# A change to a kernel

A Trainium2 kernel in raw Bass. Each change is traced through the code before it is run; then its result is given, and at the end why.

## The inputs

From the reference program:

~~~python
kernel_name = 'mk_vit_tower_cls_d1_tok_img768_r4_34ed23'
~~~

The reference program's inputs, by name, type and shape:

~~~text
x: float32 [16, 128, 128, 3]
cls_tok: float32 [1, 1, 192]
L0_tok_W: float32 [768, 192]
L0_tok_b: float32 [192]
L0_attn_Wq: float32 [12, 192, 16]
L0_attn_Wk: float32 [12, 192, 16]
L0_attn_Wv: float32 [12, 192, 16]
L0_attn_bq: float32 [12, 16]
L0_attn_bk: float32 [12, 16]
L0_attn_bv: float32 [12, 16]
L0_attn_Wo: float32 [192, 192]
L0_attn_bo: float32 [192]
L0_ffn_slot_params: float32 [192, 8, 4]
L0_ffn_scale: float32 []
L0_ffn_W_down: float32 [8, 192, 24]
L0_ffn_b_down: float32 [8, 24]
L0_ffn_W_up: float32 [8, 24, 192]
L0_ffn_b_up: float32 [8, 192]
~~~

## The kernel

This version passes the check below. Parts that the changes do not touch are left out, as marked.

~~~python
from contextlib import ExitStack
import concourse.bass as bass
from concourse import mybir
F32 = mybir.dt.float32
BF16 = mybir.dt.bfloat16
ALU = mybir.AluOpType
ACT = mybir.ActivationFunctionType
AX = mybir.AxisListType
B, NPATCH, D, PIX = 16, 64, 192, 768
HEADS, HD = 12, 16
TOK = NPATCH + 1
EXPERTS, SLOTS, HID = 8, 4, 24
NS = EXPERTS * SLOTS
PAIRS = B // 2
KC = 2
DC = D // KC
PC = PIX // 128
# ... lines 18 to 23 left out
GROUPS = B // 4
EARLY_IMAGES = B - 4
# ... lines 26 to 29 left out
MASKED = -1e30
# ... lines 31 to 41 left out
def vit_tower_kernel(nc, xt, wtok, pack_a, pack_b, pack_c, out_tok, out_cls):
    with ExitStack() as ctx:
        def sb(name, shape, dt=F32):
            return ctx.enter_context(nc.sbuf_tensor(name, shape, dt))
        def sem(name):
            return ctx.enter_context(nc.semaphore(name))
        ident = sb("ident", [128, 128])
        ident_b = sb("ident_b", [128, 128], BF16)
        causal = sb("causal", [128, HC, TOK], BF16)
        slot_mask = sb("slot_mask", [64, 129], BF16)
        head_mask = sb("head_mask", [DC, HC])
        cls_head_mask = sb("cls_head_mask", [HEADS, HP, VW])
        cls_row_mask = sb("cls_row_mask", [128, GROUPS, B])
        powers = sb("powers", [128, 3])
        halves = sb("halves", [DC, KC, SLOTS])
        wt = sb("wt", [128, PC, D])
        pa = sb("pa", [128, width(FIELDS_A)])
        pb = sb("pb", [DC, width(FIELDS_B)])
# ... lines 60 to 65 left out
        cls_in, b_tok, b_o, b_v = field("cls"), field("btok"), field("bo"), field("bv")
# ... lines 67 to 76 left out
        slot_ss = sb("slot_ss", [DC, KC, SLOTS])
# ... lines 78 to 81 left out
        h_tok = sb("h_tok", [128, D])
# ... lines 83 to 86 left out
        ln1_t = sb("ln1_t", [DC, KC, 2, TOK])
# ... lines 88 to 98 left out
        ctx_n = sb("ctx_n", [128, D])
        ctx_t = sb("ctx_t", [DC, KC, 128])
        ln2_bn = sb("ln2_bn", [128, 6])
# ... lines 102 to 107 stand in the diff
        c_sum = sb("c_sum", [128, 1])
        c_inv = sb("c_inv", [128, 1])
        comb = sb("comb", [128, 2, 2, NS])
# ... lines 111 to 114 left out
        disp = sb("disp", [64, 129])
        disp_t = sb("disp_t", [128, 64])
        disp_cls = sb("disp_cls", [64, 64])
        h_all = sb("h_all", [128, PAIRS, D])
        comb_t = sb("comb_t", [128, PAIRS, 128])
# ... lines 120 to 124 left out
        c_rstd = sb("c_rstd", [64, 2])
        cls_ln = sb("cls_ln", [64, D])
        cls_ln_t = sb("cls_ln_t", [DC, KC, 64])
        cls_v = sb("cls_v", [64, D])
        cls_v_heads = sb("cls_v_heads", [HEADS, HP, VW])
        cls_v_t = sb("cls_v_t", [DC, KC, 64])
# ... lines 131 to 133 left out
        c2_s = sb("c2_s", [64, 7])
        cls_xn = sb("cls_xn", [64, D])
        cls_xn_t = sb("cls_xn_t", [DC, KC, 64])
# ... lines 137 to 145 left out
        bank = [ctx.enter_context(nc.psum_tensor(f"bank{i}", [128, 512], F32)) for i in (4, 5, 6, 7)]
        s_ps = ctx.enter_context(nc.psum_tensor("s_ps", [128, KC, 512], F32))
        pt_ps = ctx.enter_context(nc.psum_tensor("pt_ps", [128, 2, 512], F32))
# ... lines 149 to 158 stand in the diff
        idle_ready, cls_values, cls_bo, cls_xn_col, slot_inv_ready = (sem(n) for n in (
            "idle_ready", "cls_values", "cls_bo", "cls_xn_col", "slot_inv_ready"))
        (tok_done, ln1t_done, qk_done, v_done, s_done, pta_done, ptb_done, pv_done, ot_done, wo_done, xnt_done,
         ll_done, dc_done, xx_done) = (sem(n) for n in (
             "tok_done", "ln1t_done", "qk_done", "v_done", "s_done", "pta_done", "ptb_done", "pv_done", "ot_done",
             "wo_done", "xnt_done", "ll_done", "dc_done", "xx_done"))
        (h_ready, hbo_ready, ln1_step, ln1t_ready, q_ready, k_ready, km_act_ready, km_dve_ready, v_ready, smax_ready, ssub_ready,
         probs_ready, pta_ready, ptb_ready, pinv_ready, ctx_ready, ctxt_ready, h1_ready, ln2_step, xnt_ready,
         cmax_ready, cexp_ready, cinv_ready, comb_ready, dmax_ready, dexp_ready, dinv_ready, disp_ready,
         dcls_ready, dispt_ready, combt_ready, slots_ready) = (sem(n) for n in (
# ... lines 169 to 174 left out
        passed = sem("passed")
        hid_done, hid_ready, ys_done, ys_ready, y_done, y_ready, yc_done, yc_ready, out_sp, out_act = (sem(n) for n in (
            "hid_done", "hid_ready", "ys_done", "ys_ready", "y_done", "y_ready", "yc_done", "yc_ready",
# ... lines 178 to 184 stand in the diff
                 + [f"norm2_{i}" for i in range(1, LN2_STEPS)]
                 + "xn xn_turned xn_t logits max exp inv comb comb_turned comb_t".split())
        CLS = {name: i + 1 for i, name in enumerate(names)}
        def has(eng, s, n):
            if not isinstance(n, int) or n > 0:
                eng.wait_ge(s, n)
        def settled(eng):
            eng.sem_inc(passed, 1)
        def capped(n):
            return min(n, PAIRS) if isinstance(n, int) else n
        def all_slots(eng, run):
# ... lines 196 to 202 stand in the diff
        PC_PARTS = [slice(0, PC // 2), slice(PC // 2, PC)]
        block = ctx.enter_context(nc.Block())
        @block.sync
        def _(sp):
            for i, part in enumerate(PC_PARTS):
                sp.dma_start(wt[:, part, :], wtok[:, part, :]).then_inc(in_wt[i], 16)
            sp.dma_start(xt_next[:, :, :], xt[1]).then_inc(in_next, 16)
            sp.dma_start(pb[:, :], pack_b).then_inc(in_b, 16)
# ... lines 211 to 214 left out
            for first, end in ((0, 3), (3, PAIRS - 2), (PAIRS - 1, PAIRS)):
                sp.wait_ge(y_ready, end)
                sp.dma_start(out_tok[:, first:end, :], h_all[:, first:end, :]).then_inc(out_sp, 16)
# ... lines 218 to 221 left out
        def _(pool):
            made = [0]
            def then(instruction):
                made[0] += 1
                instruction.then_inc(const_a, 1)
                pool.wait_ge(const_a, made[0])
            def keep(tile, compare, fill, base, pattern, channel):
                then(pool.affine_select(out=tile, in_=tile, compare_op=compare, fill=fill, base=base,
                                        pattern=pattern, channel_multiplier=channel))
# ... lines 231 to 239 left out
            then(pool.memset(causal[:, :, :], 0.0))
            for b in range(2):
                keep(causal[64 * b:64 * b + 64], ALU.is_ge, MASKED, 1, [[0, HC], [-1, TOK]], 1)
            then(pool.memset(cls_head_mask[:, :, :], 1.0))
# ... lines 244 to 288 stand in the diff
            def two_transposes(dst, src, rows):
                for kc in range(KC):
                    last = tr(dst[0:DC, kc * rows:(kc + 1) * rows], src[0:rows, kc * DC:(kc + 1) * DC],
                              ident[0:rows, 0:rows])
                return last
# ... lines 294 to 297 left out
            def keep_clock(n, bank):
                for _ in range(n):
                    mm(bank[:, 0:2 * 128], idle[:, 0:128], idle[:, :], start=True, stop=True)
            def cls_part(result):
                if result == "ln_turned":
# ... lines 303 to 309 stand in the diff
                if result == "v_turned":
                    pe.wait_ge(cls_step, CLS["v_heads"])
                    two_transposes(cls_ps, cls_v, 64).then_inc(cls_step, 1)
                if result == "wo_ps":
                    pe.wait_ge(in_c, 16)
                    pe.wait_ge(cls_step, CLS["v_t"])
                    two_chunks(cls_ps[0:64, 0:D], lambda k: cls_v_t[:, k, :], lambda k: w_o[:, k, :])\
                        .then_inc(cls_step, 1)
                if result == "xn_turned":
                    pe.wait_ge(cls_step, CLS["xn"])
                    pe.wait_ge(q_ready, 2)
                    two_transposes(qx_ps, cls_xn, 64).then_inc(cls_step, 1)
# ... lines 322 to 324 left out
                if result == "comb_turned":
                    pe.wait_ge(cls_step, CLS["comb"])
                    tr(cls_end_ps[:, 0:64], cc[:, :, :].rearrange("p b s -> p (b s)"), ident[0:64, 0:64])\
                        .then_inc(cls_step, 1)
            def queries_and_keys(p):
# ... lines 330 to 333 left out
                for m in range(KC):
                    q_rhs = lambda k: ln1_t[:, k, :, 1:TOK]
                    k_rhs = lambda k: ln1_t[:, k, :, :]
                    two_chunks(qx_ps[0:DC, m * 128:(m + 1) * 128], lambda k: w_q[:, k, m * DC:(m + 1) * DC], q_rhs)
# ... lines 338 to 349 stand in the diff
                    for i, part in enumerate(PC_PARTS):
# ... lines 351 to 357 stand in the diff
                two_chunks(vm_ps[0:64, 0:D], lambda k: ln1_t[:, k, 0, 1:TOK], lambda k: w_v[:, k, :])
                two_chunks(vm_ps[64:128, 0:D], lambda k: ln1_t[:, k, 1, 1:TOK], lambda k: w_v[:, k, :])\
                    .then_inc(v_done, 1)
            def scores(p, m, early):
                if m == 0:
                    if early and p == 0:
                        pe.wait_ge(const_a, CAUSAL)
                    pe.wait_ge(q_ready, p + 1)
# ... lines 366 to 376 left out
            def turn_probs(p):
# ... lines 378 to 387 left out
            def context(p, early):
# ... lines 389 to 396 left out
                for i in range(HP):
                    for b in range(2):
                        last = mm(o_ps[64 * b:64 * b + 64, i * VW:(i + 1) * VW],
                                  probs_t[:, i, 64 * b:64 * b + 64], v_pairs[:, b, i, :],
                                  start=False, stop=True, skip_group_check=True)
# ... lines 402 to 408 stand in the diff
            def turn_norm1(p):
                pe.wait_ge(ln1_step, LN1_STEPS * (p + 1))
                has(pe, ctx_ready, p - 1)
                two_transposes(o_ps, ln1, 128).then_inc(ln1t_done, 1)
            def projection(p):
# ... lines 414 to 423 stand in the diff
                if early and p == 0:
                    pe.wait_ge(cls_xn_col, 1)
                    pe.wait_ge(const_a, SLOT_MASK)
                    pe.wait_ge(slot_step, SLOT_STEPS)
                two_chunks(kl_ps[:, 0:NS], lambda k: xn_t[:, k, 0:128], lambda k: slot_dirs[:, k, 0, :])
                mm(kl_ps[0:64, 64:64 + 129], ident_b[0:64, 0:64], slot_mask[:, :], start=True, stop=False)
                two_chunks(kl_ps[0:64, 64:64 + 129],
                           lambda k: slot_dirs[:, k, :, :].rearrange("p b s -> p (b s)"),
                           lambda k: xn_t[:, k, :], first=False).then_inc(ll_done, 1)
            def turn_weights(p):
                pe.wait_ge(disp_ready, p + 1)
                pe.wait_ge(comb_ready, p + 1)
# ... lines 436 to 447 stand in the diff
                last.then_inc(xx_done, 1)
            def slot(t, there):
                early = isinstance(t, int)
                if early and t == 1:
# ... lines 452 to 508 stand in the diff
                    at = g * 64 + images.start * SLOTS
                    last = two_chunks(hid_ps[32 * j:32 * j + 32, at:at + len(images) * SLOTS],
                                      lambda k: w_down[:, k, n, :],
                                      lambda k: slots_t[:, k, images.start:images.stop, n * SLOTS:(n + 1) * SLOTS])
                last.then_inc(hid_done, 1)
            def slot_outputs(c):
                for g in range(NG):
                    if c == GROUPS - 1:
                        pe.wait_ge(hid_ready, EXPERTS + 4 * (g + 1))
                    last = mm(ys_bank[c][:, 0:D],
                              hidden[:, g, 4 * c:4 * c + 4, :, :].rearrange("p b e s -> p (b e s)"),
                              w_up[:, g, :], start=g == 0, stop=g == NG - 1)
                last.then_inc(ys_done, 1)
            def token_outputs(p):
# ... lines 523 to 528 left out
                mm(y_bank[p % 3][:, 0:D], comb_t[half, p, :], y_slots[half, p // 2, :], start=True, stop=True)\
                    .then_inc(y_done, 1)
            def cls_outputs(c):
                pe.wait_ge(ys_ready, c + 1)
# ... lines 533 to 572 stand in the diff
            slot_outputs(GROUPS - 1)
            keep_clock(WAIT_BIAS, qx_ps)
# ... lines 575 to 578 left out
        def _(dve):
            dve.memset(table[:, :], 0.0)
            dve.memset(idle[:, :], 0.0).then_inc(idle_ready, 1)
            dve.memset(v_pairs[:, :, :, :], 0.0).then_inc(slot_step, 1)
            dve.memset(comb[:, :, :, :], 0.0).then_inc(slot_step, 1)
            dve.memset(hidden[:, :, :, :, :], 0.0).then_inc(hidden_zero, 1)
# ... lines 585 to 597 stand in the diff
            def cls_value():
                dve.wait_ge(cls_step, CLS["v_ps"])
                dve.tensor_tensor(cls_v[:, :], cls_ps[0:64, 0:D], b_v[0:64], ALU.add).then_inc(cls_step, 1)
                dve.wait_ge(cls_step, CLS["v"])
                dve.tensor_copy(cls_v_heads[:, :, 0:2 * HD], cls_v[0:HEADS].rearrange("h (p w) -> h p w", p=HP))\
                   .then_inc(cls_step, 1)
                dve.wait_ge(cls_step, CLS["v_heads"])
                dve.wait_ge(const_a, CLS_HEADS)
# ... lines 606 to 609 left out
            def norm2_variance(bn, mv, s, src, step, base):
# ... lines 611 to 617 left out
                dve.tensor_scalar(s[:, 1:2], mv[:, 1:2], float(D), None, ALU.mult).then_inc(step, 1)
            def norm2_scaled(mv, s, src, dst, step, base):
                dve.wait_ge(step, base + 4)
                dve.tensor_scalar(s[:, 4:5], s[:, 2:3], L2_EPS, s[:, 3:4], ALU.mult, ALU.add).then_inc(step, 1)
                dve.wait_ge(step, base + 5)
                dve.reciprocal(s[:, 5:6], s[:, 4:5]).then_inc(step, 1)
                dve.wait_ge(step, base + 6)
                dve.tensor_scalar(dst, src, mv[:, 0:1], s[:, 5:6], ALU.subtract, ALU.mult).then_inc(step, 1)
            def cls_output():
                dve.wait_ge(cls_step, CLS["wo_ps"])
                dve.tensor_tensor(cls_h[:, :], cls_ps[0:64, 0:D], b_o[0:64], ALU.add).then_inc(cls_bo, 1)
                dve.wait_ge(cls_bo, 1)
                dve.tensor_tensor(cls_h[:, :], cls_h[:, :], cls_in[0:64], ALU.add).then_inc(cls_step, 1)
                dve.wait_ge(cls_step, CLS["h"])
                norm2_variance(c2_bn, c2_mv, c2_s, cls_h[:, :], cls_step, CLS["h"])
            def cls_norm2():
                norm2_scaled(c2_mv, c2_s, cls_h[:, :], cls_xn[:, :], cls_step, CLS["h"])
# ... lines 635 to 650 left out
            def slot_directions():
# ... lines 652 to 654 left out
                dve.tensor_reduce(slot_ss[:, :, :], slot_sq[:, :, :].rearrange("d k (n s) -> d k s n", s=SLOTS),
                                  AX.X, ALU.add).then_inc(slot_step, 1)
                dve.wait_ge(slot_step, 7)
                dve.tensor_scalar(slot_ss[:, :, :], slot_ss[:, :, :], L2_EPS, None, ALU.add).then_inc(slot_step, 1)
                dve.wait_ge(slot_step, 8)
                dve.reciprocal(slot_inv[:, :, :], slot_ss[:, :, :]).then_inc(slot_step, 1)
                dve.wait_ge(slot_step, 9)
# ... lines 662 to 670 left out
                last.then_inc(slot_step, 1)
            def largest_scores(p):
# ... lines 673 to 676 left out
                for m in range(KC):
                    dve.wait_ge(smax_ready, KC * p + m + 1)
                    has(dve, probs_ready, KC * (p - 1) + m + 1)
                    dve.tensor_tensor(
# ... lines 681 to 694 stand in the diff
                if early and p == 0:
                    dve.wait_ge(const_a, HEAD_MASK)
                for h in range(ACT_HEADS, HC):
                    last = dve.tensor_scalar(k_heads[:, :, :, h, :],
# ... lines 699 to 709 stand in the diff
                settled(dve)
                dve.bn_aggr(ln1_mv[:, :], ln1_bn[:, :]).then_inc(ln1_step, 1)
                dve.wait_ge(ln1_step, LN1_STEPS * p + 2)
                dve.tensor_scalar(ln1_rstd[:, 0:1], ln1_mv[:, 1:2], LN_EPS, None, ALU.add).then_inc(ln1_step, 1)
            def norm1(p):
                dve.wait_ge(ln1_step, LN1_STEPS * p + 4)
                has(dve, ln1t_done, p)
                dve.tensor_scalar(ln1[:, :], h_tok[:, :], ln1_mv[:, 0:1], ln1_rstd[:, 1:2],
                                  ALU.subtract, ALU.mult).then_inc(ln1_step, 1)
            def largest_logits(p):
                dve.wait_ge(ll_done, p + 1)
                has(dve, cexp_ready, p)
                has(dve, dexp_ready, p)
                dve.tensor_reduce(c_max[:, :], kl_ps[:, 0:NS], AX.X, ALU.max, negate=True).then_inc(cmax_ready, 1)
                dve.tensor_reduce(d_max[:, :], kl_ps[0:64, 64:64 + 129], AX.X, ALU.max, negate=True)\
                   .then_inc(dmax_ready, 1)
            def normalise_context(p):
# ... lines 727 to 732 left out
                dve.tensor_tensor(
# ... lines 734 to 736 left out
                    ALU.mult).then_inc(ctx_ready, 1)
            def routing_weights(p):
# ... lines 739 to 751 left out
                dve.tensor_scalar(disp[:, :], d_exp[:, :], d_inv[:, 0:1], None, ALU.mult).then_inc(disp_ready, 1)
            def spread_values(p):
                dve.wait_ge(v_done, p + 1)
                has(dve, pv_done, p)
                for b in range(2):
                    rows = slice(64 * b, 64 * b + 64)
                    for e in range(2):
                        head = lambda x: x[rows].rearrange("p (i e d) -> p e i d", e=2, d=HD)[:, e]
                        last = dve.tensor_tensor(v_pairs[64 * e:64 * e + 64, b, :, HD * e:HD * e + HD],
                                                 head(vm_ps[:, 0:D]), head(b_v), ALU.add)
# ... lines 762 to 821 stand in the diff
                token_residual(p)
            dve.wait_ge(yc_done, 1)
            dve.tensor_tensor(cls_out[:, :], yc_ps[0:B, 0:D], cls_h[0:B, :], ALU.add).then_inc(yc_ready, 1)
        @block.scalar
        def _(act):
            for i, part in enumerate(PC_PARTS):
                act.dma_start(xt_first[:, part, :], xt[0, :, part, :]).then_inc(in_first[i], 16)
            act.dma_start(pa[:, :], pack_a).then_inc(in_a, 16)
            def load_table(function):
                act.wait_ge(idle_ready, 1)
                act.activation(table[:, :], table[:, :], function)
            def halves_of(ps, n):
                return ps[0:DC, 0:2 * n].rearrange("p (k r) -> p k r", k=KC)
            def exponentials(p):
# ... lines 836 to 843 left out
            def queries(p):
                act.wait_ge(qk_done, p + 1)
                has(act, s_done, KC * p)
                for m in range(KC):
                    last = act.activation(q_t[:, m, :], qx_ps[0:DC, m * 128:(m + 1) * 128], ACT.Identity,
                                          bias=b_q[0:DC, m:m + 1])
                last.then_inc(q_ready, 1)
            def keys(p):
                has(act, km_dve_ready, p)
                for m in range(KC):
                    last = act.activation(k_t[:, m, :], kl_ps[0:DC, m * 2 * TOK:(m + 1) * 2 * TOK], ACT.Identity,
                                          bias=b_k[0:DC, m:m + 1])
                last.then_inc(k_ready, 1)
            def spread_keys(p, early):
# ... lines 858 to 865 left out
            def turned_norm2(p):
                act.wait_ge(xnt_done, p + 1)
                has(act, ll_done, p)
                act.activation(xn_t[:, :, 0:128], halves_of(qx_ps, 128), ACT.Copy).then_inc(xnt_ready, 1)
            def turned_probs(p):
                act.wait_ge(pta_done, p + 1)
                has(act, pv_done, p)
                turned = pt_ps[:, :, 0:HPC * 128].rearrange("p m (i q) -> p m i q", i=HPC)
                act.activation(probs_t[:, 0:HPC, :], turned[:, 0], ACT.Copy).then_inc(pta_ready, 1)
                act.wait_ge(ptb_done, p + 1)
                act.activation(probs_cls_t[:, :], pt_ps[0:HEADS, 1, HPC * 128:(HPC + 1) * 128], ACT.Copy)
                act.activation(probs_t[:, HPC:HP, :], turned[:, 1], ACT.Copy).then_inc(ptb_ready, 1)
            def routing(p):
# ... lines 879 to 886 left out
            def turned_weights(p):
                act.wait_ge(dc_done, p + 1)
                has(act, xx_done, p)
                act.activation(disp_t[:, :], qx_ps[:, 0:64], ACT.Copy).then_inc(dispt_ready, 1)
                act.activation(comb_t[:, p, :], qx_ps[:, 128:256], ACT.Copy).then_inc(combt_ready, 1)
            def turned_context(p, bank):
                act.wait_ge(ot_done, p + 1)
                has(act, wo_done, p)
                act.activation(ctx_t[:, :, :], halves_of(bank, 128), ACT.Copy).then_inc(ctxt_ready, 1)
            def turned_norm1(p):
                act.wait_ge(ln1t_done, p + 1)
                has(act, v_done, p)
                for k in range(KC):
                    last = act.activation(ln1_t[:, k, :, 1:TOK],
                                          o_ps[0:DC, k * 128:(k + 1) * 128].rearrange("p (b r) -> p b r", b=2),
                                          ACT.Copy)
                last.then_inc(ln1t_ready, 1)
            def slot_inputs(p):
                act.wait_ge(xx_done, p + 1)
# ... lines 906 to 945 stand in the diff
                    rows = slice(32 * j, 32 * j + 32)
                    at = g * 64 + images.start * SLOTS
# ... lines 948 to 953 stand in the diff
            turned_norm2(PAIRS - 2)
# ... lines 955 to 967 stand in the diff
            load_table(ACT.Gelu)
            turned_weights(PAIRS - 1)
            slot_inputs(PAIRS - 1)
# ... lines 971 to 973 left out
            act.dma_start(out_tok[:, PAIRS - 2, :], h_all[:, PAIRS - 2, :]).then_inc(out_act, 16)
# ... lines 975 to 983 left out
def kernel(**inputs):
# ... lines 985 to 991 left out
    wt = a["tok_W"].reshape(PC, 128, D).transpose(1, 0, 2)
# ... lines 993 to 1027 left out
~~~

## The check

Each version is built for the chip and then run in the instruction-level simulator with its race detector on. The run must end, and the outputs must be finite and agree with the reference within bounds. A version can fail by a data race, a semaphore race, a deadlock, NaN or inf, wrong values, a read of memory that it has not written, or a refusal by the build. The simulator fills memory that was never written with NaN and refuses most reads of bytes that still belong to an earlier tile.

## Change 1, to the kernel above

~~~diff
--- before.py
+++ after.py
@@ -102,6 +102,7 @@
         ln2_mv = sb("ln2_mv", [128, 2])
         ln2_s = sb("ln2_s", [128, 7])
         xn = sb("xn", [128, D])
+        xn_last = sb("xn_last", [128, D])
         xn_t = sb("xn_t", [DC, KC, 129])
         c_max = sb("c_max", [128, 1])
         c_exp = sb("c_exp", [128, NS])
@@ -149,10 +150,12 @@
         qx_ps, kl_ps, vm_ps, o_ps = bank
         cls_ps = pt_ps[:, 0, :]
         cls_end_ps = s_ps[:, 1, :]
+        tok_first_ps, tok_second_ps = vm_ps, s_ps[:, 0, :]
         hid_ps = s_ps[:, 0, :]
         ys_bank = [s_ps[:, 1, :], pt_ps[:, 0, :], pt_ps[:, 1, :], vm_ps]
         y_bank = [o_ps, pt_ps[:, 0, :], pt_ps[:, 1, :]]
         yc_ps = s_ps[:, 1, :]
+        last_context_ps = pt_ps[:, 0, :]
         in_next, in_a, in_b, in_c = (sem(n) for n in ("in_next", "in_a", "in_b", "in_c"))
         in_first, in_wt = [sem("in_first_0"), sem("in_first_1")], [sem("in_wt_0"), sem("in_wt_1")]
         const_a, hidden_zero, slot_step, cls_step = (sem(n) for n in ("const_a", "hidden_zero", "slot_step", "cls_step"))
@@ -178,7 +181,7 @@
             "out_sp", "out_act"))
         SLOT_STEPS = 10
         WAIT_INPUTS, WAIT_EMBEDDING, WAIT_NORM1, WAIT_KEYS, WAIT_NORM2, WAIT_SOFTMAX, WAIT_GELU, WAIT_BIAS = (
-            12, 6, 0, 12, 13, 6, 12, 6)
+            12, 0, 8, 0, 13, 0, 12, 6)
         IDENT, POWERS, HEAD_MASK, CAUSAL, CLS_HEADS, SLOT_MASK, CONSTANTS = 2, 5, 8, 12, 15, 18, 23
         LN1_STEPS, LN2_STEPS = 5, 7
         names = ("stats mean var_eps rstd ln ln_turned ln_t v_ps v v_heads v_turned v_t wo_ps h".split()
@@ -196,7 +199,7 @@
             def peeled(first, end):
                 for t in range(first, end):
                     run(t, lambda k: 0 <= t + k < PAIRS)
-            peeled(-2, 2)
+            peeled(1, 2)
             with eng.Fori(2, PAIRS - 2) as t:
                 run(t, lambda k: True)
             peeled(PAIRS - 2, PAIRS - 1)
@@ -244,45 +247,52 @@
             keep(cls_head_mask[:, :, 0:2 * HD].rearrange("h p (e d) -> h p e d", e=2), ALU.is_equal, 0.0, 0,
                  [[-2, HP], [-1, 2], [0, HD]], 1)
             keep(cls_head_mask[:, :, 2 * HD:VW], ALU.is_equal, 0.0, 0, [[-2, HP], [-1, 2]], 1)
-            then(pool.memset(slot_mask[:, :], 0.0))
-            for b in range(2):
-                then(pool.memset(slot_mask[NS * b:NS * b + NS, 64 * (1 - b):64 * (1 - b) + 64], MASKED))
-            then(pool.memset(cls_row_mask[:, :, :], 1.0))
-            for b in range(4):
-                keep(cls_row_mask[NS * b:NS * b + NS], ALU.is_equal, 0.0, -b, [[-4, GROUPS], [1, B]], 0)
-            assert made[0] == CONSTANTS
+            def late_masks():
+                then(pool.memset(slot_mask[:, :], 0.0))
+                for b in range(2):
+                    then(pool.memset(slot_mask[NS * b:NS * b + NS, 64 * (1 - b):64 * (1 - b) + 64], MASKED))
+                then(pool.memset(cls_row_mask[:, :, :], 1.0))
+                for b in range(4):
+                    keep(cls_row_mask[NS * b:NS * b + NS], ALU.is_equal, 0.0, -b, [[-4, GROUPS], [1, B]], 0)
+                assert made[0] == CONSTANTS
             def power(dst, src, exponents, step, n):
                 pool.wait_ge(step, n)
                 pool.tensor_tensor(dst, src, exponents, ALU.pow).then_inc(step, 1)
-            def norm1(p):
+            def norm1_power(p):
                 power(ln1_rstd[:, 1:2], ln1_rstd[:, 0:1], powers[:, 0:1], ln1_step, LN1_STEPS * p + 3)
+            def residual(p):
                 pool.wait_ge(h_ready, p + 1)
                 pool.tensor_tensor(h_all[:, p, :], h_tok[:, :], b_o, ALU.add).then_inc(hbo_ready, 1)
+            def norm2_powers(p):
+                power(ln2_s[:, 2:4], ln2_s[:, 0:2], powers[:, 1:3], ln2_step, LN2_STEPS * p + 3)
+            def cls_share(p):
+                pool.wait_ge(disp_ready, p + 1)
+                has(pool, xx_done, p)
+                settled(pool)
+                pool.tensor_scalar(disp_cls[:, :], ident[0:64, 0:64], disp[:, 128:129], None,
+                                   ALU.mult).then_inc(dcls_ready, 1)
             def slot(t, there):
-                early = isinstance(t, int)
-                if early and t == -2:
-                    pool.wait_ge(in_a, 16)
-                    power(c_rstd[:, 1:2], c_rstd[:, 0:1], powers[0:64, 0:1], cls_step, CLS["var_eps"])
-                if early and t == 0:
-                    power(c2_s[:, 2:4], c2_s[:, 0:2], powers[0:64, 1:3], cls_step, CLS["norm2_3"])
-                if there(-1):
-                    power(ln2_s[:, 2:4], ln2_s[:, 0:2], powers[:, 1:3], ln2_step, LN2_STEPS * (t - 1) + 3)
-                if there(2) and not (early and t == -1):
-                    norm1(t + 2)
-                if early and t == -2:
-                    norm1(1)
-                if early and t == -1:
-                    power(slot_ss[:, :, :], slot_ss[:, :, :], halves[:, :, :], slot_step, 6)
-                if there(-1):
-                    p = t - 1
-                    pool.wait_ge(disp_ready, p + 1)
-                    has(pool, xx_done, p)
-                    settled(pool)
-                    pool.tensor_scalar(disp_cls[:, :], ident[0:64, 0:64], disp[:, 128:129], None,
-                                       ALU.mult).then_inc(dcls_ready, 1)
+                norm2_powers(t - 1)
+                if there(2):
+                    norm1_power(t + 2)
+                    residual(t + 2)
+                cls_share(t - 1)
+            pool.wait_ge(in_a, 16)
+            norm1_power(0)
+            power(c_rstd[:, 1:2], c_rstd[:, 0:1], powers[0:64, 0:1], cls_step, CLS["var_eps"])
+            residual(0)
+            norm1_power(1)
+            residual(1)
+            late_masks()
+            power(slot_ss[:, :, :], slot_ss[:, :, :], halves[:, :, :], slot_step, 6)
+            power(c2_s[:, 2:4], c2_s[:, 0:2], powers[0:64, 1:3], cls_step, CLS["norm2_3"])
+            norm1_power(2)
+            residual(2)
             all_slots(pool, slot)
-            slot(PAIRS - 1, lambda k: k <= 0)
-            slot(PAIRS, lambda k: k < 0)
+            norm2_powers(PAIRS - 2)
+            norm2_powers(PAIRS - 1)
+            cls_share(PAIRS - 2)
+            cls_share(PAIRS - 1)
         @block.tensor
         def _(pe):
             mm, tr = pe.matmul, pe.transpose
@@ -303,7 +313,6 @@
                     pe.wait_ge(cls_step, CLS["ln"])
                     two_transposes(cls_ps, cls_ln, 64).then_inc(cls_step, 1)
                 if result == "v_ps":
-                    pe.wait_ge(in_b, 16)
                     pe.wait_ge(cls_step, CLS["ln_t"])
                     two_chunks(cls_ps[0:64, 0:D], lambda k: cls_ln_t[:, k, :], lambda k: w_v[:, k, :])\
                         .then_inc(cls_step, 1)
@@ -338,12 +347,10 @@
                     last = two_chunks(kl_ps[0:DC, m * 2 * TOK:(m + 1) * 2 * TOK],
                                       lambda k: w_k[:, k, m * DC:(m + 1) * DC], k_rhs)
                 last.then_inc(qk_done, 1)
-            def embedding(p, first=False):
+            def embedding(p, bank, first=False):
                 if not first:
                     pe.wait_ge(in_next, 16 * p)
                 has(pe, slots_ready, p - 3)
-                if isinstance(p, int):
-                    has(pe, h_ready, p)
                 has(pe, v_ready, p - 1)
                 x = xt_first if first else xt_next
                 for c in range(PC):
@@ -351,7 +358,7 @@
                         if first and c == part.start:
                             pe.wait_ge(in_wt[i], 16)
                             pe.wait_ge(in_first[i], 16)
-                    last = mm(vm_ps[:, 0:D], x[:, c, :], wt[:, c, :], start=c == 0, stop=c == PC - 1)
+                    last = mm(bank[:, 0:D], x[:, c, :], wt[:, c, :], start=c == 0, stop=c == PC - 1)
                 last.then_inc(tok_done, 1)
             def values(p):
                 has(pe, h_ready, capped(p + 2))
@@ -402,7 +409,7 @@
                 last.then_inc(pv_done, 1)
             def turn_context(p, bank):
                 pe.wait_ge(ctx_ready, p + 1)
-                if bank is kl_ps:
+                if bank is not last_context_ps:
                     has(pe, cexp_ready, p)
                     has(pe, dexp_ready, p)
                 two_transposes(bank, ctx_n, 128).then_inc(ot_done, 1)
@@ -414,10 +421,10 @@
                 pe.wait_ge(ctxt_ready, p + 1)
                 has(pe, ln1t_ready, capped(p + 3))
                 two_chunks(o_ps[:, 0:D], lambda k: ctx_t[:, k, :], lambda k: w_o[:, k, :]).then_inc(wo_done, 1)
-            def turn_norm2(p):
+            def turn_norm2(p, tokens):
                 pe.wait_ge(ln2_step, LN2_STEPS * (p + 1))
                 has(pe, q_ready, capped(p + 3))
-                two_transposes(qx_ps, xn, 128).then_inc(xnt_done, 1)
+                two_transposes(qx_ps, tokens, 128).then_inc(xnt_done, 1)
             def logits(p, early):
                 pe.wait_ge(xnt_ready, p + 1)
                 has(pe, k_ready, capped(p + 3))
@@ -436,12 +443,12 @@
                 settled(pe)
                 tr(qx_ps[:, 128:256], comb[:, :, :, :].rearrange("p c b s -> p (c b s)"), ident[:, :])
                 tr(qx_ps[:, 0:64], disp[:, 0:128], ident[0:64, 0:64]).then_inc(dc_done, 1)
-            def slot_inputs(p):
+            def slot_inputs(p, tokens):
                 pe.wait_ge(dispt_ready, p + 1)
                 pe.wait_ge(dcls_ready, p + 1)
                 has(pe, v_ready, capped(p + 3))
                 for kc in range(KC):
-                    mm(vm_ps[0:DC, kc * 64:(kc + 1) * 64], xn[:, kc * DC:(kc + 1) * DC], disp_t[:, :],
+                    mm(vm_ps[0:DC, kc * 64:(kc + 1) * 64], tokens[:, kc * DC:(kc + 1) * DC], disp_t[:, :],
                        start=True, stop=False)
                     last = mm(vm_ps[0:DC, kc * 64:(kc + 1) * 64], cls_xn[:, kc * DC:(kc + 1) * DC],
                               disp_cls[:, :], start=False, stop=True)
@@ -452,57 +459,25 @@
                     pe.wait_ge(cls_xn_col, 1)
                 if there(1):
                     queries_and_keys(t + 1)
-                if early and t == -2:
-                    pe.wait_ge(idle_ready, 1)
-                    keep_clock(WAIT_INPUTS, vm_ps)
-                if early and t == 0:
-                    pe.wait_ge(cls_bo, 1)
-                    turn_probs(0)
-                if there(2) and not (early and t == -1):
-                    embedding(t + 2, early and t == -2)
-                if early and t == -2:
-                    pe.wait_ge(const_a, IDENT)
-                    cls_part("ln_turned")
-                    keep_clock(WAIT_EMBEDDING, o_ps)
-                    embedding(1)
-                    cls_part("v_ps")
-                    keep_clock(WAIT_NORM1, o_ps)
-                if early and t == -1:
-                    values(0)
-                    cls_part("v_turned")
-                    keep_clock(WAIT_KEYS, o_ps)
-                    cls_part("wo_ps")
-                if early and t == PAIRS - 2:
+                if there(2):
+                    embedding(t + 2, vm_ps)
+                else:
                     pe.wait_ge(slots_ready, PAIRS - 3)
                     pe.wait_ge(v_ready, PAIRS - 1)
                     keep_clock(WAIT_NORM2, vm_ps)
-                if there(-1):
-                    turn_norm2(t - 1)
-                if there(0):
-                    if not (early and t == 0):
-                        turn_probs(t)
-                if there(-1):
-                    logits(t - 1, early)
-                if there(0):
-                    context(t, early)
-                if there(1):
-                    if not (early and t == -1):
-                        values(t + 1)
-                    scores(t + 1, 0, early)
-                if early and t == 0:
-                    cls_part("xn_turned")
-                if there(-1):
-                    turn_weights(t - 1)
-                if there(0):
-                    turn_context(t, kl_ps)
-                if there(1):
-                    scores(t + 1, 1, early)
+                turn_norm2(t - 1, xn)
+                turn_probs(t)
+                logits(t - 1, early)
+                context(t, early)
+                values(t + 1)
+                scores(t + 1, 0, early)
+                turn_weights(t - 1)
+                turn_context(t, kl_ps)
+                scores(t + 1, 1, early)
                 if there(2):
                     turn_norm1(t + 2)
-                if there(-1):
-                    slot_inputs(t - 1)
-                if there(0):
-                    projection(t)
+                slot_inputs(t - 1, xn)
+                projection(t)
             def hidden_units(images):
                 for n in range(EXPERTS):
                     g, j = divmod(n, 4)
@@ -533,40 +508,71 @@
                 last = mm(yc_ps[0:B, 0:D], cls_comb_t[:, c, :], y_slots[:, c, :], start=c == 0, stop=c == GROUPS - 1)
                 if c == GROUPS - 1:
                     last.then_inc(yc_done, 1)
+            pe.wait_ge(idle_ready, 1)
+            keep_clock(WAIT_INPUTS, vm_ps)
+            embedding(0, tok_first_ps, True)
+            embedding(1, tok_second_ps)
+            pe.wait_ge(const_a, IDENT)
+            turn_norm1(0)
+            cls_part("ln_turned")
+            keep_clock(WAIT_NORM1, qx_ps)
+            pe.wait_ge(cls_step, CLS["ln_t"])
+            pe.wait_ge(in_b, 16)
+            queries_and_keys(0)
+            cls_part("v_ps")
+            values(0)
+            turn_norm1(1)
+            cls_part("v_turned")
+            pe.wait_ge(q_ready, 1)
+            pe.wait_ge(k_ready, 1)
+            queries_and_keys(1)
+            scores(0, 0, True)
+            scores(0, 1, True)
+            cls_part("wo_ps")
+            embedding(2, vm_ps)
+            pe.wait_ge(cls_bo, 1)
+            turn_probs(0)
+            context(0, True)
+            values(1)
+            scores(1, 0, True)
+            cls_part("xn_turned")
+            turn_context(0, kl_ps)
+            scores(1, 1, True)
+            turn_norm1(2)
+            projection(0)
             all_slots(pe, slot)
             pe.wait_ge(ssub_ready, KC * PAIRS)
             pe.wait_ge(slots_ready, EARLY_IMAGES // 2)
             hidden_units(range(0, EARLY_IMAGES))
             cls_part("logits")
             turn_probs(PAIRS - 1)
-            turn_norm2(PAIRS - 2)
             pe.wait_ge(v_ready, PAIRS)
             keep_clock(WAIT_SOFTMAX, vm_ps)
             context(PAIRS - 1, True)
+            turn_norm2(PAIRS - 2, xn)
+            turn_context(PAIRS - 1, last_context_ps)
             logits(PAIRS - 2, True)
-            pe.wait_ge(xnt_ready, PAIRS - 1)
-            turn_context(PAIRS - 1, qx_ps)
-            keep_clock(WAIT_SOFTMAX // 2, vm_ps)
             projection(PAIRS - 1)
             turn_weights(PAIRS - 2)
             cls_part("comb_turned")
-            slot_inputs(PAIRS - 2)
+            pe.wait_ge(cls_step, CLS["comb_t"])
             pe.wait_ge(hid_ready, EXPERTS)
-            pe.wait_ge(cls_step, CLS["comb_t"])
-            for c in range(GROUPS - 1):
-                slot_outputs(c)
+            slot_outputs(0)
+            slot_outputs(1)
+            slot_inputs(PAIRS - 2, xn)
             pe.wait_ge(combt_ready, PAIRS - 1)
-            turn_norm2(PAIRS - 1)
-            for p in range(2):
+            turn_norm2(PAIRS - 1, xn_last)
+            slot_outputs(2)
+            logits(PAIRS - 1, True)
+            for p in range(3):
                 token_outputs(p)
-            logits(PAIRS - 1, True)
-            for p in range(2, EARLY_IMAGES // 2):
+            cls_outputs(0)
+            turn_weights(PAIRS - 1)
+            for p in range(3, EARLY_IMAGES // 2):
                 token_outputs(p)
-            turn_weights(PAIRS - 1)
-            for c in range(GROUPS - 1):
-                cls_outputs(c)
-            slot_inputs(PAIRS - 1)
-            keep_clock(WAIT_BIAS, o_ps)
+            slot_inputs(PAIRS - 1, xn_last)
+            cls_outputs(1)
+            cls_outputs(2)
             pe.wait_ge(slots_ready, PAIRS)
             hidden_units(range(EARLY_IMAGES, B))
             keep_clock(WAIT_GELU, qx_ps)
@@ -585,13 +591,13 @@
             dve.wait_ge(slot_step, 2)
             dve.memset(v_pairs[0:64, :, :, 2 * HD:2 * HD + 1], 1.0).then_inc(slot_step, 1)
             dve.memset(v_pairs[64:128, :, :, 2 * HD + 1:VW], 1.0).then_inc(slot_step, 1)
-            def cls_norm():
-                dve.wait_ge(in_a, 16)
+            def cls_statistics():
                 dve.bn_stats(c_bn[:, :], cls_in[0:64]).then_inc(cls_step, 1)
                 dve.wait_ge(cls_step, CLS["stats"])
                 dve.bn_aggr(c_mv[:, :], c_bn[:, :]).then_inc(cls_step, 1)
                 dve.wait_ge(cls_step, CLS["mean"])
                 dve.tensor_scalar(c_rstd[:, 0:1], c_mv[:, 1:2], LN_EPS, None, ALU.add).then_inc(cls_step, 1)
+            def cls_norm():
                 dve.wait_ge(cls_step, CLS["rstd"])
                 dve.tensor_scalar(cls_ln[:, :], cls_in[0:64], c_mv[:, 0:1], c_rstd[:, 1:2], ALU.subtract, ALU.mult)\
                    .then_inc(cls_step, 1)
@@ -681,14 +687,16 @@
                         s_sub[:, m * HC:(m + 1) * HC, :], src[:, m],
                         s_max[:, m * HC:(m + 1) * HC].unsqueeze(2).to_broadcast([128, HC, TOK]), ALU.subtract)\
                        .then_inc(ssub_ready, 1)
-            def residual_and_norm2(p):
+            def residual_and_variance(p):
                 dve.wait_ge(wo_done, p + 1)
                 dve.wait_ge(hbo_ready, p + 1)
                 dve.tensor_tensor(h_all[:, p, :], o_ps[:, 0:D], h_all[:, p, :], ALU.add).then_inc(h1_ready, 1)
                 dve.wait_ge(h1_ready, p + 1)
                 norm2_variance(ln2_bn, ln2_mv, ln2_s, h_all[:, p, :], ln2_step, LN2_STEPS * p)
-                has(dve, xx_done, p)
-                norm2_scaled(ln2_mv, ln2_s, h_all[:, p, :], xn[:, :], ln2_step, LN2_STEPS * p)
+            def norm2(p, tokens):
+                if tokens is xn:
+                    has(dve, xx_done, p)
+                norm2_scaled(ln2_mv, ln2_s, h_all[:, p, :], tokens[:, :], ln2_step, LN2_STEPS * p)
             def spread_keys(p, early):
                 dve.wait_ge(k_ready, p + 1)
                 has(dve, s_done, KC * p)
@@ -699,11 +707,11 @@
                                              k_t[:, :, :].rearrange("d m (b j) -> d m b j", j=TOK),
                                              head_mask[:, h:h + 1], None, ALU.mult)
                 last.then_inc(km_dve_ready, 1)
-            def norm1_statistics(p):
+            def norm1_statistics(p, bank):
                 dve.wait_ge(tok_done, p + 1)
                 has(dve, hbo_ready, p)
                 has(dve, ln1_step, LN1_STEPS * p)
-                dve.tensor_tensor(h_tok[:, :], vm_ps[:, 0:D], b_tok, ALU.add).then_inc(h_ready, 1)
+                dve.tensor_tensor(h_tok[:, :], bank[:, 0:D], b_tok, ALU.add).then_inc(h_ready, 1)
                 dve.wait_ge(h_ready, p + 1)
                 dve.bn_stats(ln1_bn[:, :], h_tok[:, :]).then_inc(ln1_step, 1)
                 dve.wait_ge(ln1_step, LN1_STEPS * p + 1)
@@ -762,60 +770,61 @@
                 last.then_inc(v_ready, 1)
             def slot(t, there):
                 early = isinstance(t, int)
-                if early and t == -2:
-                    cls_norm()
-                if there(0):
-                    largest_scores(t)
-                if there(-1):
-                    residual_and_norm2(t - 1)
-                if early and t == 0:
-                    cls_output()
-                if there(1):
-                    spread_keys(t + 1, early)
-                if there(2) and not (early and t == -1):
-                    norm1_statistics(t + 2)
-                if early and t == 0:
-                    cls_norm2()
-                if there(-1):
-                    largest_logits(t - 1)
+                largest_scores(t)
+                residual_and_variance(t - 1)
+                norm2(t - 1, xn)
+                spread_keys(t + 1, early)
+                if there(2):
+                    norm1_statistics(t + 2, vm_ps)
+                largest_logits(t - 1)
                 if there(2):
                     norm1(t + 2)
-                if early and t == -2:
-                    norm1_statistics(1)
-                    cls_value()
-                if there(-1):
-                    routing_weights(t - 1)
-                if there(0):
-                    normalise_context(t)
-                if there(1):
-                    spread_values(t + 1)
-                if early and t == -1:
-                    slot_directions()
+                routing_weights(t - 1)
+                normalise_context(t)
+                spread_values(t + 1)
             def slot_biases(c):
                 dve.wait_ge(ys_done, c + 1)
                 dve.tensor_tensor(y_slots[:, c, :], ys_bank[c][:, 0:D], b_up, ALU.add).then_inc(ys_ready, 1)
             def token_residual(p):
                 dve.wait_ge(y_done, p + 1)
                 dve.tensor_tensor(h_all[:, p, :], y_bank[p % 3][:, 0:D], h_all[:, p, :], ALU.add).then_inc(y_ready, 1)
+            dve.wait_ge(in_a, 16)
+            norm1_statistics(0, tok_first_ps)
+            cls_statistics()
+            norm1(0)
+            cls_norm()
+            norm1_statistics(1, tok_second_ps)
+            cls_value()
+            norm1(1)
+            spread_keys(0, True)
+            spread_values(0)
+            slot_directions()
+            largest_scores(0)
+            cls_output()
+            spread_keys(1, True)
+            norm1_statistics(2, vm_ps)
+            cls_norm2()
+            norm1(2)
+            normalise_context(0)
+            spread_values(1)
             all_slots(dve, slot)
             largest_scores(PAIRS - 1)
-            residual_and_norm2(PAIRS - 2)
+            residual_and_variance(PAIRS - 2)
+            norm2(PAIRS - 2, xn)
             cls_largest_logit()
             normalise_context(PAIRS - 1)
             largest_logits(PAIRS - 2)
             cls_weights()
+            residual_and_variance(PAIRS - 1)
             routing_weights(PAIRS - 2)
+            norm2(PAIRS - 1, xn_last)
             cls_rows()
-            residual_and_norm2(PAIRS - 1)
-            for c in range(GROUPS - 1):
-                slot_biases(c)
-            for p in range(2):
-                token_residual(p)
+            slot_biases(0)
+            slot_biases(1)
             largest_logits(PAIRS - 1)
-            for p in range(2, 4):
-                token_residual(p)
+            slot_biases(2)
             routing_weights(PAIRS - 1)
-            for p in range(4, EARLY_IMAGES // 2):
+            for p in range(EARLY_IMAGES // 2):
                 token_residual(p)
             slot_biases(GROUPS - 1)
             for p in range(EARLY_IMAGES // 2, PAIRS):
@@ -906,40 +915,18 @@
                 act.activation(slots_t[:, :, bass.ds(2 * p, 2), :].rearrange("d k b s -> d k (b s)"),
                                halves_of(vm_ps, 64), ACT.Copy).then_inc(slots_ready, 1)
             def slot(t, there):
-                early = isinstance(t, int)
-                if early and t == -2:
-                    act.wait_ge(cls_step, CLS["ln_turned"])
-                    act.activation(ln1_t[:, :, :, 0], halves_of(cls_ps, 64)[:, :, 0:2], ACT.Copy)
-                    act.activation(cls_ln_t[:, :, :], halves_of(cls_ps, 64), ACT.Copy).then_inc(cls_step, 1)
-                if there(0):
-                    exponentials(t)
-                if there(1):
-                    queries(t + 1)
-                    keys(t + 1)
-                    if early and t == 0:
-                        turned_probs(0)
-                    spread_keys(t + 1, early)
-                if early and t == -1:
-                    act.wait_ge(cls_step, CLS["v_turned"])
-                    act.activation(cls_v_t[:, :, :], halves_of(cls_ps, 64), ACT.Copy).then_inc(cls_step, 1)
-                if there(-1):
-                    turned_norm2(t - 1)
-                if there(0) and not (early and t == 0):
-                    turned_probs(t)
-                if there(-1):
-                    routing(t - 1)
-                    turned_weights(t - 1)
-                if early and t == 0:
-                    act.wait_ge(cls_step, CLS["xn_turned"])
-                    act.activation(cls_xn_t[:, :, :], halves_of(qx_ps, 64), ACT.Copy).then_inc(cls_step, 1)
-                    act.activation(xn_t[:, :, 128:129], halves_of(qx_ps, 64)[:, :, 0:1], ACT.Copy)\
-                       .then_inc(cls_xn_col, 1)
-                if there(0):
-                    turned_context(t, kl_ps)
+                exponentials(t)
+                queries(t + 1)
+                keys(t + 1)
+                spread_keys(t + 1, False)
+                turned_norm2(t - 1)
+                turned_probs(t)
+                routing(t - 1)
+                turned_weights(t - 1)
+                turned_context(t, kl_ps)
                 if there(2):
                     turned_norm1(t + 2)
-                if there(-1):
-                    slot_inputs(t - 1)
+                slot_inputs(t - 1)
             def hidden_units(images):
                 for n in range(EXPERTS):
                     g, j = divmod(n, 4)
@@ -948,6 +935,26 @@
                     act.activation(hidden[rows, g, images.start:images.stop, n, :],
                                    hid_ps[rows, at:at + len(images) * SLOTS].rearrange("p (b s) -> p b s", s=SLOTS),
                                    ACT.Gelu, bias=b_down[rows, g:g + 1]).then_inc(hid_ready, 1)
+            turned_norm1(0)
+            act.wait_ge(cls_step, CLS["ln_turned"])
+            act.activation(ln1_t[:, :, :, 0], halves_of(cls_ps, 64)[:, :, 0:2], ACT.Copy)
+            act.activation(cls_ln_t[:, :, :], halves_of(cls_ps, 64), ACT.Copy).then_inc(cls_step, 1)
+            queries(0)
+            keys(0)
+            turned_norm1(1)
+            spread_keys(0, True)
+            act.wait_ge(cls_step, CLS["v_turned"])
+            act.activation(cls_v_t[:, :, :], halves_of(cls_ps, 64), ACT.Copy).then_inc(cls_step, 1)
+            queries(1)
+            keys(1)
+            exponentials(0)
+            turned_probs(0)
+            spread_keys(1, True)
+            act.wait_ge(cls_step, CLS["xn_turned"])
+            act.activation(cls_xn_t[:, :, :], halves_of(qx_ps, 64), ACT.Copy).then_inc(cls_step, 1)
+            act.activation(xn_t[:, :, 128:129], halves_of(qx_ps, 64)[:, :, 0:1], ACT.Copy).then_inc(cls_xn_col, 1)
+            turned_context(0, kl_ps)
+            turned_norm1(2)
             all_slots(act, slot)
             exponentials(PAIRS - 1)
             turned_probs(PAIRS - 1)
@@ -955,13 +962,13 @@
             act.wait_ge(cls_step, CLS["max"])
             act.activation(cc_exp[:, :], cls_end_ps[0:64, 0:NS], ACT.Exp, bias=cc_max[:, 0:1],
                            accum_out=cc_sum[:, 0:1]).then_inc(cls_step, 1)
+            turned_context(PAIRS - 1, last_context_ps)
+            routing(PAIRS - 2)
             act.wait_ge(hid_done, 1)
             act.wait_ge(hidden_zero, 1)
             hidden_units(range(0, EARLY_IMAGES))
-            turned_context(PAIRS - 1, qx_ps)
+            turned_weights(PAIRS - 2)
             load_table(ACT.Exp)
-            routing(PAIRS - 2)
-            turned_weights(PAIRS - 2)
             slot_inputs(PAIRS - 2)
             turned_norm2(PAIRS - 1)
             routing(PAIRS - 1)
~~~

### Trace

1. Hunks in order.
- SBUF: new `xn_last` [128, 192] fp32, 768 B a partition.
- PSUM aliases: `tok_first_ps` = `vm_ps`, `tok_second_ps` = `s_ps[:, 0, :]`, `last_context_ps` = `pt_ps[:, 0, :]`.
- `WAIT_*` counts change; `peeled(-2, 2)` becomes `peeled(1, 2)`.
- Pool: `late_masks` deferred (`const_a` 16..23), explicit prologue and tail.
- PE: `in_b` wait leaves `v_ps`; `embedding` takes a bank and loses `has(pe, h_ready, p)`; `turn_context` test changed; `turn_norm2` and `slot_inputs` take `tokens`; explicit prologue; tail reordered.
- DVE: `cls_norm` and `residual_and_norm2` split; `norm1_statistics` takes a bank; explicit prologue; tail reordered.
- ACT: explicit prologue; tail reordered, `turned_context(7)` reads `last_context_ps`.

2. Removed waits.
- `in_b` now precedes `queries_and_keys(0)` and `v_ps` on PE.
- `in_a` heads the DVE and Pool prologues.
- `h_ready`: `embedding(1)` writes `s_ps[:, 0]`, while DVE reads `vm_ps` for p=0, so the banks differ.
- `embedding(2)` into `vm_ps` waits `v_ready` ≥ 1, raised after `norm1_statistics(0)` and `spread_values(0)`.
- At t=1, `embedding(3)` waits `v_ready` ≥ 2. `spread_values(1)` follows `norm1_statistics(2)` on DVE, and `values(1)` waited `h_ready` ≥ 3. Both readers of `vm_ps` are covered.

3. Does `scores(0, 0)` overwrite `tok_second_ps` before DVE reads it? PE first runs `turn_norm1(1)`, waiting `ln1_step` ≥ 10, which `norm1(1)` raises after `norm1_statistics(1)`. The read has finished by then.

4. Prologue progress, by hand.
- DVE `norm1_statistics(0)` takes `ln1_step` to 3, `cls_statistics` takes `cls_step` to 3.
- Pool `norm1_power(0)` gives 4, the `c_rstd` power gives `cls_step` 4, `residual(0)` gives `hbo_ready` 1.
- DVE `norm1(0)` gives 5, `cls_norm` gives `cls_step` 5. PE turns both (6), ACT copies (7).
- DVE `norm1_statistics(1)` has `hbo_ready` 1 and `tok_done` 2; `cls_value` needs `v_ps` (8), issued after `queries_and_keys(0)`.
- PE `values(0)` needs `h_ready` ≥ 2, already raised. `turn_norm1(1)` needs `norm1(1)`, which follows `cls_value`. `v_turned` needs 10, from `cls_value`.
- PE `queries_and_keys(1)` needs `turned_norm1(1)` on ACT, which precedes its `v_turned` wait.
- `scores(0)` needs DVE `spread_keys(0)`, issued after `norm1(1)`. DVE `slot_directions` needs Pool's power at `slot_step` 6, reached after `residual(1)` and `late_masks`, neither of which waits on later work.
- `cls_output` needs `wo_ps` (13), issued after `scores(0, 1)`. Pool's `c2_s` power follows, then `norm1_power(2)`.
No cycle appears in the printed waits.

5. `o_ps` in the prologue. `turn_norm1(1)` has `has(pe, ctx_ready, 0)`, no wait; does ACT still read p=0? `queries_and_keys(0)` consumes `ln1_t` through its left-out waits (lines 330 to 333), and PE also waited `cls_step` ≥ 7, raised on ACT after `turned_norm1(0)`. That orders it. `context(0)` follows `queries_and_keys(1)`, which consumes `turned_norm1(1)`.

6. `ln1_t` and the column 0 copy. `turned_norm1(1)` waits `v_done` ≥ 1, and `values(0)` follows `queries_and_keys(0)`; the Trainium skill, "TensorE: Matmul & The Clock Gate", states that matmuls end in program order. The column 0 copy carries no increment; the next ACT copy raises `ln_t`. That pair is moved unchanged, and PE now waits `cls_step` ≥ 7 explicitly.

7. The new neighbours: `queries_and_keys(1)` now precedes `scores(0)`.
- PE side: `pe.wait_ge(q_ready, 1)` and `pe.wait_ge(k_ready, 1)` guard `qx_ps` and `kl_ps`.
- ACT `queries(1)` waits `s_done` ≥ 2 before rewriting `q_t`, raised by `scores(0, 1)`.
- `keys(1)` waits `km_dve_ready` ≥ 1 before rewriting `k_t`. ACT's own `spread_keys(0)` read of `k_t` was consumed by the scores already awaited.
- `xn_turned` waits `q_ready` ≥ 2 for `qx_ps`.
- `turn_context(0, kl_ps)` has no wait on `k_ready` ≥ 2 in print, but `scores(1, 0)` precedes it and consumes `k_heads`, made from `keys(1)`. Lines 366 to 376 hold that wait and are left out.

8. `cls_ps` = `pt_ps[:, 0]`: `turn_probs(0)` waits `cls_bo` ≥ 1, the last DVE read. `wo_ps` waits `v_t`. The bank passes cleanly.

9. Late masks. `logits(0)` waits `const_a` ≥ 18. `then` still counts in sequence: 15, then 3 for `slot_mask`, 5 for `cls_row_mask`, total 23, matching `CONSTANTS`. The wait for `cls_row_mask` lies in left-out lines.

10. Loop. t=1 is peeled, t=2..5 in `Fori`, t=6 peeled with `there(2)` false. Every dropped `there(-1)`, `there(0)`, `there(1)` is true over 1..6. In `embedding`, t=1 gives p=3; the prologue covered 0..2. ACT passes `early` False, and its p=0 case stays in the prologue. Counters match the earlier layout.

11. Tail, `pt_ps[:, 0]`. `turn_context(7, last_context_ps)` waits `ctx_ready` ≥ 8, which follows `context(7)`, the consumer of `turned_probs(7)`. If `is` fails on the view the extra waits `cexp_ready` ≥ 7 would deadlock against `logits(6)`; the same Python object is passed, so `is not` is false. `slot_outputs(1)` then writes this bank after `projection(7)` waited `ctxt_ready` ≥ 8.

12. Tail, `qx_ps` and `kl_ps`.
- `turn_norm2(6)`: prior ACT reader `turned_weights(5)` is covered by `slot_inputs(5)` (`dispt_ready` 6) and `slots_ready` ≥ 6, which follows the `comb_t` copy on ACT.
- `turn_weights(6)` follows `logits(6)` waiting `xnt_ready` ≥ 7.
- `turn_norm2(7)` waits `combt_ready` ≥ 7.
- `logits(6)` into `kl_ps`: `projection(6)` waited `ctxt_ready` ≥ 7. `logits(7)` follows `turn_weights(6)`, downstream of `routing(6)`.

13. `xn_last`. DVE `norm2(7, xn_last)` writes it; PE reads it after `ln2_step` ≥ 56. Could Pool's `norm2_powers(7)` block `cls_share(6)`? It waits `ln2_step` ≥ 52, from `residual_and_variance(7)`, which needs `projection(7)`; that precedes `slot_inputs(6)` on PE. DVE `routing_weights(6)` needs ACT `routing(6)`, placed before the Gelu block. No cycle forms. `ln2_s` for p=7 is written after `norm2(6)`, whose results were awaited by `turn_norm2(6)` ahead of `projection(7)`.

14. Tail, `y_bank`. `token_outputs(0)` writes `o_ps`, read by `residual_and_variance(7)`, covered by `ln2_step` ≥ 56. `token_outputs(1)` writes `pt_ps[:, 0]` and `token_outputs(2)` writes `pt_ps[:, 1]`, which `slot_biases(1)` and `slot_biases(2)` read. The earlier order needed the same guard, since p=2 followed `slot_outputs(2)`; the waits are in lines 523 to 528, left out. DVE reaches `slot_biases(2)` after `largest_logits(7)`, and `logits(7)` precedes the token outputs, so such a wait can be met. `token_outputs(3..5)` need `token_residual(0..2)`, after `routing_weights(7)`, which by then needs only ACT `routing(7)`.

15. `yc_ps` = `s_ps[:, 1]`: `cls_outputs(0)` waits `ys_ready` ≥ 1, the read of `ys_bank[0]`. `slot_outputs(0)` waited `comb_t`. `vm_ps` for `slot_inputs(7)`: `dispt_ready` ≥ 8 follows ACT `slot_inputs(6)`. `hidden_units` of the last images writes `s_ps[:, 0]`, a separate bank from the open `yc_ps` group.

16. `c_exp` and `c_inv` for the class path against `routing(6)` sit in left-out lines; `cc_*` names are separate.

17. Weighing. No printed line yields a certain fault. The riskiest new access is `token_outputs(2)` into `pt_ps[:, 1]` right after `slot_outputs(2)`, whose guard is not printed; among printed ones, `scores(0, 0)` over `tok_second_ps` is closed by `pe.wait_ge(ln1_step, LN1_STEPS * (p + 1))` in `turn_norm1(1)`. The forecast is a pass, with a data race in the reordered tail as the next likeliest result.

Verdict before the run: it passes the check (chance of passing: 62 in 100).

### Result

The version passed the check.

## Why change 1 passed

A near version failed with a data race:

~~~text
RaceCondition: Single-core race (core 0)
READ(pb) without proper synchronization with prior op WRITE(pb) that updates in_b to 16, but this READ only waited on in_b >= 0. The prior op is SDMA packets on HWDGE queue of SP (qSPDynamicHW) engines 0,1,2,3,4,5,6,7,8,9,10,11,12,13,14,15 (#3 on engine 0).
Prior Instruction I-55 :  SP DMACopy out=[dt.float32@pb_set:[[1152, 96], [1, 1152]]] in=[dt.float32@pack_b_set:[[1152, 96], [1, 1152]]] queue=qSPDynamicHW mode=Copy oob_is_err=True cce_op=AluOpType.bypass single_packet=False ant_dge_precooked=True  update:S[in_b]+=16
[cut]
~~~

From that version to this one:

~~~diff
--- before.py
+++ after.py
@@ -314,5 +314,4 @@
                     two_transposes(cls_ps, cls_ln, 64).then_inc(cls_step, 1)
                 if result == "v_ps":
-                    pe.wait_ge(in_b, 16)
                     pe.wait_ge(cls_step, CLS["ln_t"])
                     two_chunks(cls_ps[0:64, 0:D], lambda k: cls_ln_t[:, k, :], lambda k: w_v[:, k, :])\
@@ -519,4 +518,5 @@
             keep_clock(WAIT_NORM1, qx_ps)
             pe.wait_ge(cls_step, CLS["ln_t"])
+            pe.wait_ge(in_b, 16)
             queries_and_keys(0)
             cls_part("v_ps")
~~~

The weakest place is PE's first read of `pb`. SP loads it with `sp.dma_start(pb[:, :], pack_b).then_inc(in_b, 16)`. In the kernel before the change the only printed wait on `in_b` stood inside `cls_part("v_ps")`. That ran at t = -2, ahead of `queries_and_keys(0)` at t = -1, so it covered the query and key matmuls too.

The new prologue issues `queries_and_keys(0)` before `cls_part("v_ps")`. The near version left the wait in `v_ps`, too late, and the message reports a `READ(pb)` that "only waited on in_b >= 0" against I-55, the write of `pb`. The reader's line is cut. It is likely the first `w_q` matmul of `queries_and_keys(0)`: the fields of `pb` are not printed, but 1152 columns equal 3 × 2 × 192, which fits `w_q`, `w_k` and `w_v`.

The passing version puts `pe.wait_ge(in_b, 16)` directly before `queries_and_keys(0)`, which also covers `v_ps` and `values(0)` behind it.

The rule comes from the message and from the Trainium skill, "DMA: Bandwidth & Descriptors": a DMA's data has landed only once its semaphore holds the full 16. On a chip the near version could multiply by weights not yet loaded (not run).

The trace in hindsight. Step 2 decided it: "`in_b` now precedes `queries_and_keys(0)` and `v_ps` on PE". It did not say that the wait had to move, and step 17 ranked two PSUM accesses as riskiest without naming `pb`.

Steps 4, 5, 7, 9, 14 and 16 rested on left-out lines. Step 14's "needs only ACT `routing(7)`" cannot be checked in print. The pass settles, for the simulator, the open doubts: `token_outputs(1)` and `token_outputs(2)` against `slot_biases`, `turn_context(0, kl_ps)` against `keys(1)`, and the late `cls_row_mask`.

To carry over. When a prologue is reordered in raw Bass, find the new first reader of each DMA-loaded tile on each engine and check that the wait for the full 16 stands before it, on that engine or on one whose later signal it has waited for. A wait inside one helper may have been covering reads that the new order moves ahead of it.
